# A change to a kernel

A Trainium2 kernel in raw Bass. Each change is traced through the code before it is run; then its result is given, and at the end why.

## The inputs

From the reference program:

~~~python
kernel_name = 'mk_gnn_preln_d1_gnn_r8_2a8192'
~~~

The reference program's inputs, by name, type and shape:

~~~text
x: float32 [12500, 256]
src: int32 [200000]
dst: int32 [200000]
edge_attr_32: float32 [200000, 32]
L0_gnn_W0: float32 [256, 256]
L0_gnn_a_src0: float32 [4, 64]
L0_gnn_a_dst0: float32 [4, 64]
L0_gnn_b0: float32 [256]
L0_gnn_W1: float32 [256, 256]
L0_gnn_a_src1: float32 [4, 64]
L0_gnn_a_dst1: float32 [4, 64]
L0_gnn_b1: float32 [256]
~~~

## The kernel

This version passes the check below. Parts that the changes do not touch are left out, as marked.

~~~python
from contextlib import ExitStack
import concourse.bass as bass
from concourse import mybir
ALU = mybir.AluOpType
ACT = mybir.ActivationFunctionType
AX = mybir.AxisListType
F32 = mybir.dt.float32
BF16 = mybir.dt.bfloat16
I32 = mybir.dt.int32
I16 = mybir.dt.int16
P = 128
BIG = 1.0e30
def wide(ap, axis, n):
    shape = list(ap.shape)
    return ap.unsqueeze(axis).broadcast_to(shape[:axis] + [n] + shape[axis:])
def two_layer_graph_attention(nc, x, src, dst, edge_attr, W0, a_src0, a_dst0, b0, W1, a_src1, a_dst1, b1, out):
    N, D = x.shape
    E = src.shape[0]
    H, C = a_src0.shape
    HC = H * C
    HW = C + 2
    ROW = H * HW
    KC = D // P
    SLOTS = 14
    CH = SLOTS * P
    CHUNKS = -(-E // CH)
    FULL = E // CH
    TAIL = E - FULL * CH
    NB = 4
    STEPS = -(-(CHUNKS + N // P) // (2 * NB)) * (2 * NB)
    HALF_STEPS = STEPS // 2
    NPAD = N + P
    CAP = 20000.0
    LEAST = 1.0e-30
    PARTS = [(0, 4), (4, 7), (7, 10), (10, SLOTS)]
    DVE_PARTS = 3
    assert CHUNKS == FULL + 1 and CHUNKS % NB == 0 and CHUNKS < P and D == HC and KC == 2 and N < CAP
    GROUP = 4
    GROUPS = N // (GROUP * P)
    REST = N - GROUPS * GROUP * P
    XB = 4
    TURNS = GROUPS // XB
    assert GROUPS % XB == 0 and P < REST <= 2 * P
    with ExitStack() as ctx:
        def sb(name, shape, dt=F32):
            return ctx.enter_context(nc.sbuf_tensor(name, shape, dt))
        def sem(name):
            return ctx.enter_context(nc.semaphore(name))
        def dram(name, shape, dt):
            return nc.dram_tensor(name, shape, dt, kind="Internal").ap()
        table = [dram("table0", [NPAD, ROW], F32), dram("table1", [NPAD, ROW], F32)]
        E_DST, E_FIRST, E_LAST, E_TURN, E_SRC = range(5)
        edges = dram("edges", [CHUNKS + 1, P, 5 * SLOTS], F32)
        dst_row = dram("dst_row", [CHUNKS + 1, CH], I16)
        M_A, M_B, M_X, M_Y = range(4)
        marks = dram("marks", [CHUNKS + 1, 4 * P], F32)
        act_pad = dram("act_pad", [NPAD, D], F32)
        bank = [ctx.enter_context(nc.psum_tensor(f"bank{i}", [P, 512], F32)) for i in range(8)]
        rows_all = sb("rows_all", [P, NB, SLOTS, ROW])
        G = [rows_all[:, u] for u in range(NB)]
        G4 = [g.rearrange("p t (h c) -> p t h c", h=H) for g in G]
        CR = CHUNKS + 1
        spare = rows_all[0:CR].rearrange("p u t c -> p (u t c)")
        edges_c = spare[:, 0:5 * CH].rearrange("c (p f t) -> c p f t", f=5, t=SLOTS)
        dst_c = spare[:, 5 * CH:6 * CH].bitcast(I32)
        src_c = spare[:, 6 * CH:7 * CH].bitcast(I32)
        cap_c = spare[:, 7 * CH:8 * CH]
        ident = sb("ident", [P, P])
        ones = sb("ones", [P, P])
        iota_i = sb("iota_i", [P, P], I32)
        iota_f = sb("iota_f", [P, P])
        node_i = sb("node_i", [P, 1], I32)
        node_f = sb("node_f", [P, 1])
# ... lines 74 to 100 left out
        F_BASE, F_HEIR, F_CHUNK, F_CLAMP = range(4)
        field = sb("field", [HALF_STEPS, 4, 2])
        steps = sb("steps", [P, 4, 2 * STEPS])
        T_CHUNK, T_BASE, T_CLAMP = range(3)
# ... lines 105 to 122 left out
        dloc = sb("dloc", [P, SLOTS])
        node = sb("node", [P, 1])
        onehot = [sb(f"onehot{k}", [P, SLOTS, P]) for k in range(2)]
# ... lines 126 to 128 left out
        PITCH = SLOTS + 1
# ... lines 130 to 134 left out
        RP = P + 3
        runs = sb("runs", [H, 2 * RP])
        carry = sb("carry", [H, 2, P])
# ... lines 138 to 142 left out
        logit = sb("logit", [P, 2, H, SLOTS])
        fall = sb("fall", [P, H, SLOTS])
        weight_1 = sb("weight_1", [P, H])
        weight_r = sb("weight_r", [P, H])
# ... lines 147 to 170 left out
        tail_y = sb("tail_y", [P, D])
        pad_ready, const_ready, cast_ready = sem("pad_ready"), sem("const_ready"), sem("cast_ready")
        w_landed, a_landed, bias_landed = sem("w_landed"), sem("a_landed"), sem("bias_landed")
        dst_landed, src_landed, base_landed = sem("dst_landed"), sem("src_landed"), sem("base_landed")
        base_ready, bases_done = sem("base_ready"), sem("bases_done")
        edges_ready, edges_stored = sem("edges_ready"), sem("edges_stored")
        wT_done, wT_copied, wa_done, w_ext_ready = sem("wT_done"), sem("wT_copied"), sem("wa_done"), sem("w_ext_ready")
        prep_step, edge_step = sem("prep_step"), sem("edge_step")
        steps_ready, fields_ready, fields_done = sem("steps_ready"), sem("fields_ready"), sem("fields_done")
        gathers_begun, aggr_begun, loads_begun = sem("gathers_begun"), sem("aggr_begun"), sem("loads_begun")
        stores_begun, carries_begun = sem("stores_begun"), sem("carries_begun")
        zero_stored = sem("zero_stored")
        tail_landed, tail_ready, tail_stored = sem("tail_landed"), sem("tail_ready"), sem("tail_stored")
        x_landed = [sem(f"x_landed{b}") for b in range(XB)]
        stats_done = [sem(f"stats_done{b}") for b in range(2)]
        mv_done = [sem(f"mv_done{b}") for b in range(2)]
        sdev_done = [sem(f"sdev_done{b}") for b in range(2)]
        rstd_done = [sem(f"rstd_done{b}") for b in range(2)]
        shift_done = [sem(f"shift_done{b}") for b in range(2)]
        normed = [sem(f"normed{b}") for b in range(2)]
        hnT_done = [sem(f"hnT_done{b}") for b in range(2)]
        hnT_copied = [sem(f"hnT_copied{b}") for b in range(2)]
        rows_done = [sem(f"rows_done{b}") for b in range(2)]
        rows_copied = [sem(f"rows_copied{b}") for b in range(2)]
        rows_stored = [sem(f"rows_stored{b}") for b in range(2)]
        step_sems = ("dloc_ready turn_ready node_ready onehotT_ready part0_ready rest_ready part1_ready parts_ready ad_done "
                     "value_ready ahead_ready behind_ready run_ready onehot_ready rowT_done prior_ready a_ready b_ready carry_ready "
                     "carryT_done of_node_ready known_ready reach_ready reached_ready max_ready pre_ready logit_ready fall_ready "
                     "w_ready wmax_ready act_weighted sum_done weight1_ready weightr_ready mmax_ready absent_ready emax_ready total_max_ready "
                     "self_z_ready old_z_ready max_z_ready node_l_ready node_d_ready no_old_ready old_max_ready least_max_ready share_ready old_part_ready own_part_ready "
                     "total_ready weight_ready inv_ready summed_ready mean_ready heir_ready old_done "
                     "act_ready actT_done actT_copied row_done row_copied y_ready").split()
        s = {n: sem(n) for n in step_sems}
        s["weighted"] = [sem(f"weighted{k}") for k in range(DVE_PARTS)]
        for n in "edge_landed mark_landed self_landed x2_landed landed".split():
            s[n] = [sem(f"{n}{u}") for u in range(NB)]
        s["dst_landed"] = [sem(f"dst_landed{k}") for k in range(2)]
        stored, act_stored = sem("stored"), sem("act_stored")
        from_one = [normed, hnT_done, rows_done, hnT_copied, rows_copied]
        block = ctx.enter_context(nc.Block())
        def group_rows(ap, q, size):
            return ap[bass.ds(q * (GROUP * P), size * P), :].rearrange("(t p) c -> p t c", p=P)
        class Group:
            def __init__(self, i, j):
                self.i, self.j = i, j
                self.q = i * XB + j
                self.xb, self.turn = j % XB, i + j // XB
                self.b, self.n = j % 2, i * (XB // 2) + j // 2
                self.last = isinstance(self.q, int) and self.q == GROUPS
                self.sizes = LAST if self.last else WHOLE
        class Step:
            def __init__(self, eng, L, r, rounds_, u, counts):
                self.L, self.u, self.r = L, u % NB, r
                self.eng, self.counts, self.at = eng, counts, u
                self.i = r + L * (rounds_ + 1) + u // NB if L else r + u // NB
                self.k = self.i * NB + self.u
                self.half = u % 2
            def done(self, back):
                at = self.at + NB + 1 - back
                if at not in self.counts:
                    value = self.k + (NB + 1 - back)
                    self.counts[at] = value if isinstance(value, int) else self.eng.snap(value)
                return self.counts[at]
            def landed(self, each):
                return self.i * each + each
# ... lines 236 to 238 left out
                def run(r, first, counts, n=4, skip=0):
                    body(*[None if j < skip or j >= n else Step(eng, L, r, rounds_, first + j, counts) for j in range(4)])
# ... lines 241 to 250 left out
        CONSTS, ALL_CONSTS = 10, 17
        WHOLE, LAST = [P] * GROUP, [P, REST - P]
        @block.sync
        def _(sp):
# ... lines 255 to 274 left out
            def load_group(g):
                if not g.last:
                    sp.dma_start(xg[g.xb][:], group_rows(x, g.q, GROUP)).then_inc(x_landed[g.xb], 16)
                else:
                    r = GROUPS * GROUP * P
                    sp.dma_start(xg[g.xb][:, 0, :], x[r:r + P, :]).then_inc(x_landed[g.xb], 16)
                    sp.dma_start(xg[g.xb][0:g.sizes[1], 1, :], x[r + P:N, :]).then_inc(x_landed[g.xb], 16)
# ... lines 282 to 292 left out
            for L in range(2):
                with nc.sync.Fori(0, rounds_ + 1) as r:
                    counts = {}
                    for u in range(NB):
                        t = Step(sp, L, r, rounds_, u, counts)
                        chunk = sp.value_load(steps_i[0:1, T_CHUNK, bass.ds(t.k, 1)], min_val=0, max_val=CHUNKS)
                        base = sp.value_load(steps_i[0:1, T_BASE, bass.ds(t.k, 1)], min_val=0, max_val=N)
                        sp.wait_ge(s["reach_ready"], t.done(4))
                        nc.sync.sem_inc(loads_begun, 1)
                        sp.dma_start(edge[u][:].rearrange("p f t -> p (f t)"),
# ... lines 303 to 317 left out
                        else:
                            sp.wait_ge(zero_stored, 16)
                            sp.wait_ge(rows_stored[0], 16 * (GROUPS // 2 + 2))
                            sp.wait_ge(rows_stored[1], 16 * (GROUPS // 2))
# ... lines 322 to 334 left out
        def _(pool):
            step = [0]
            def link(ins):
                step[0] += 1
                ins.then_inc(const_ready, 1)
                pool.wait_ge(const_ready, step[0])
# ... lines 341 to 360 left out
            link(nc.gpsimd.memset(zero[:], 0.0))
            pool.dma_start(table[0][N:NPAD, :], zero[:]).then_inc(zero_stored, 16)
            link(nc.gpsimd.memset(turn[:], -BIG))
            link(nc.gpsimd.memset(value[:], 0.0))
# ... lines 365 to 370 left out
            def then(ins):
                done[0] += 1
                ins.then_inc(edge_step, 1)
                pool.wait_ge(edge_step, done[0])
# ... lines 375 to 400 left out
            then(nc.gpsimd.tensor_tensor(m[:, M_Y, 0:P - 1], hi[:, 0:P - 1], lo[:, 1:P], ALU.subtract))
            nc.gpsimd.tensor_scalar(m[:], m[:], BIG, 1.0, ALU.mult, ALU.mult).then_inc(edges_ready, 1)
            def store_group(g):
                pool.wait_ge(rows_copied[g.b], g.n * GROUP + len(g.sizes) + 1)
                if not g.last:
                    pool.dma_start(group_rows(table[0], g.q, GROUP), row0[g.b][:]).then_inc(rows_stored[g.b], 16)
                else:
                    r = GROUPS * GROUP * P
                    pool.dma_start(table[0][r:r + P, :], row0[g.b][:, 0, :]).then_inc(rows_stored[g.b], 16)
                    pool.dma_start(table[0][r + P:N, :], row0[g.b][0:g.sizes[1], 1, :]).then_inc(rows_stored[g.b], 16)
# ... lines 411 to 417 left out
            for L in range(2):
# ... lines 419 to 424 left out
                with nc.gpsimd.Fori(0, rounds_ + 1) as r:
                    counts = {}
                    for u in range(NB):
                        t = Step(pool, L, r, rounds_, u, counts)
                        pool.wait_ge(s["sum_done"], t.done(4))
                        pool.wait_ge(s["edge_landed"][u], t.landed(16))
                        nc.gpsimd.sem_inc(gathers_begun, 1)
# ... lines 432 to 437 left out
        def _(act):
# ... lines 439 to 449 left out
            def norm_group(g):
                m = len(g.sizes)
                act.wait_ge(mv_done[g.b], g.n + 1)
                nc.scalar.activation(sdev[g.b][:, 0:m], mv[g.b][:, 0:m, 1], ACT.Sqrt, bias=eps[:, 0:1]).then_inc(sdev_done[g.b], 1)
                act.wait_ge(shift_done[g.b], g.n + 1)
                if not isinstance(g.q, int) or g.q > 1:
                    for k in range(2):
                        act.wait_ge(hnT_done[k], g.i * (XB // 2 * GROUP) + (g.j // 2 - 1) * GROUP + (g.b + 1) * GROUP // 2 + 1)
                for t, r in enumerate(g.sizes):
                    nc.scalar.activation(hn[g.b][0:r, t, :], xg[g.xb][0:r, t, :], ACT.Relu,
                                         bias=shift[g.b][0:r, t:t + 1], scale=rstd[g.b][0:r, t:t + 1]).then_inc(normed[g.b], 1)
            def move_rows(g):
                if not isinstance(g.n, int) or g.n > 0:
                    act.wait_ge(rows_stored[g.b], g.n * 16)
                for t, r in enumerate(g.sizes):
                    act.wait_ge(rows_done[t % 2], g.n * GROUP + g.b * GROUP // 2 + t // 2 + 1 + 1)
                    nc.scalar.activation(row0[g.b][0:r, t, :], bank[3 + t][0:r, 0:ROW], ACT.Identity).then_inc(rows_copied[g.b], 1)
# ... lines 467 to 480 left out
                    norm_group(Group(i, j + 1))
                    move_rows(Group(i, j))
            for j in range(XB):
                norm_group(Group(TURNS - 1, j + 1))
                move_rows(Group(TURNS - 1, j))
            move_rows(Group(TURNS, 0))
            act.wait_ge(steps_ready, 1)
            def weigh_last(t):
                t0, t1 = PARTS[DVE_PARTS]
                act.wait_ge(s["w_ready"], t.done(0))
                for j in range(t0, t1):
                    for h in range(H):
                        last = nc.scalar.activation(G4[t.u][:, j, h, 0:C], G4[t.u][:, j, h, 0:C], ACT.Copy,
                                                    scale=G4[t.u][:, j, h, C:C + 1])
                last.then_inc(s["act_weighted"], 1)
            def move_actT(t):
                if t.L == 0:
                    act.wait_ge(s["actT_done"], t.done(0))
                    act.wait_ge(s["row_done"], t.done(1))
                    nc.scalar.activation(act_oT[:], bank[6][:, 0:KC * P].rearrange("c (k n) -> c k n", n=P),
                                         ACT.Copy).then_inc(s["actT_copied"], 1)
            def shares(t):
                act.wait_ge(s["node_d_ready"], t.done(0))
                nc.scalar.activation(share[:], node_d[:], ACT.Exp).then_inc(s["share_ready"], 1)
                act.wait_ge(s["share_ready"], t.done(0))
                act.wait_ge(s["old_done"], t.done(0))
                act.wait_ge(s["total_ready"], t.done(1))
                for h in range(H):
                    last = nc.scalar.activation(old_part[:, h, :], bank[5][:, h * HW:h * HW + C + 1], ACT.Copy, scale=share[:, 1, h:h + 1])
                last.then_inc(s["old_part_ready"], 1)
                act.wait_ge(s["summed_ready"], t.done(1))
                for h in range(H):
                    last = nc.scalar.activation(own_part[:, h, :], self_row[t.u][:, h * HW:h * HW + C], ACT.Copy, scale=share[:, 0, h:h + 1])
                last.then_inc(s["own_part_ready"], 1)
            def exponentials(t):
                act.wait_ge(s["fall_ready"], t.done(0))
                nc.scalar.activation(G4[t.u][:, :, :, C].rearrange("p t h -> p h t"), fall[:], ACT.Exp).then_inc(s["w_ready"], 1)
            def gelu(t):
                act.wait_ge(s["mean_ready"], t.done(0))
                if t.L == 0:
                    act.wait_ge(s["actT_done"], t.done(2))
                else:
                    act.wait_ge(s["y_ready"], t.r * NB + t.at + 3)
                    act.wait_ge(act_stored, t.r * (NB * 16) + t.at * 16 + 16)
                nc.scalar.activation(act_o[t.half][:], mean_o[:], ACT.Gelu).then_inc(s["act_ready"], 1)
            def store(t):
                base = act.value_load(steps_i[0:1, T_BASE, bass.ds(t.k, 1)], min_val=0, max_val=N)
                if t.L == 0:
                    act.wait_ge(s["row_done"], t.done(0))
                    act.wait_ge(stored, t.k * 16 + 16)
                    nc.scalar.activation(row1[:], bank[7][:, 0:ROW], ACT.Copy).then_inc(s["row_copied"], 1)
                    act.wait_ge(s["row_copied"], t.done(0))
                    nc.scalar.sem_inc(stores_begun, 1)
                    act.dma_start(table[1][bass.ds(base, P), :], row1[:]).then_inc(stored, 16)
                else:
# ... lines 536 to 542 left out
                    nc.scalar.sem_inc(stores_begun, 1)
                    act.dma_start(act_pad[bass.ds(base, P), :], act_o[t.half][:]).then_inc(act_stored, 16)
            def act_body(earlier, before, now, after):
                if now:
# ... lines 547 to 559 left out
        def _(dve):
            step = [0]
            def link(ins):
                step[0] += 1
                ins.then_inc(prep_step, 1)
                dve.wait_ge(prep_step, step[0])
# ... lines 566 to 581 left out
            def find_windows():
                dve.wait_ge(bases_done, 1)
                dve.wait_ge(cast_ready, 1)
                link(nc.vector.tensor_copy(bases[:], bank[5][:, 0:CR]))
                link(nc.vector.tensor_tensor(gap[:], bases[:, 1:CR], bases[:, 0:CHUNKS], ALU.subtract))
                link(nc.vector.tensor_copy(gap_i[:], gap[:]))
                link(nc.vector.tensor_scalar(gap_i[:], gap_i[:], 7, None, ALU.arith_shift_right))
                link(nc.vector.tensor_copy(windows[:], gap_i[:]))
                link(nc.vector.tensor_scalar(windows[:], windows[:], 1.0, None, ALU.add))
                link(nc.vector.tensor_tensor_scan(upto[:], windows[:], windows[:], 0.0, ALU.add, ALU.bypass))
                link(nc.vector.tensor_tensor(prior[:], upto[:], windows[:], ALU.subtract))
# ... lines 593 to 636 left out
            def stats_group(g):
                dve.wait_ge(x_landed[g.xb], g.turn * 16 + 16 * (2 if g.last else 1))
                for t, r in enumerate(g.sizes):
                    last = nc.vector.bn_stats(stats[g.b][0:r, t, :], xg[g.xb][0:r, t, :])
                last.then_inc(stats_done[g.b], 1)
                dve.wait_ge(stats_done[g.b], g.n + 1)
                nc.vector.sem_inc(aggr_begun, 1)
                for t, r in enumerate(g.sizes):
                    last = nc.vector.bn_aggr(mv[g.b][0:r, t, :], stats[g.b][0:r, t, :])
                last.then_inc(mv_done[g.b], 1)
            def scales_group(g):
                dve.wait_ge(sdev_done[g.b], g.n + 1)
                m = len(g.sizes)
                nc.vector.reciprocal(rstd[g.b][:, 0:m], sdev[g.b][:, 0:m]).then_inc(rstd_done[g.b], 1)
                dve.wait_ge(rstd_done[g.b], g.n + 1)
                nc.vector.scalar_tensor_tensor(out=shift[g.b][:, 0:m], in0=mv[g.b][:, 0:m, 0], scalar=-1.0,
                                               in1=rstd[g.b][:, 0:m], op0=ALU.mult, op1=ALU.mult).then_inc(shift_done[g.b], 1)
            def copy_tile(g, t):
                k = t % 2
                done = g.n * GROUP + g.b * GROUP // 2 + t // 2
                dve.wait_ge(rows_done[k], done + 1)
                dve.wait_ge(hnT_done[k], done + 1 + 1)
                nc.vector.tensor_copy(hnT[k][:, :, 0:g.sizes[t]],
                                      bank[1 + k][:, 0:KC * P].rearrange("c (k n) -> c k n", n=P)[:, :, 0:g.sizes[t]]
                                      ).then_inc(hnT_copied[k], 1)
            def between(g, after):
                copy_tile(g, 0)
                stats_group(after)
                copy_tile(g, 1)
                scales_group(after)
                for t in range(2, GROUP):
                    copy_tile(g, t)
            stats_group(Group(0, 0))
            scales_group(Group(0, 0))
            with nc.vector.Fori(0, TURNS - 1) as i:
                for j in range(XB):
                    between(Group(i, j), Group(i, j + 1))
            for j in range(XB):
                between(Group(TURNS - 1, j), Group(TURNS - 1, j + 1))
            for t in range(len(LAST)):
                copy_tile(Group(TURNS, 0), t)
            dve.wait_ge(bias_landed, 32)
            def logits_of(u):
                return self_row[u][:].rearrange("p (h c) -> p c h", h=H)[:, C:HW, :]
            def one_hots_of_nodes(t):
                dve.wait_ge(s["edge_landed"][t.u], t.landed(16))
                dve.wait_ge(s["onehot_ready"], t.done(1))
                nc.vector.tensor_scalar(dloc[:], edge[t.u][:, E_DST, :], steps[:, F_BASE, bass.ds(t.k, 1)], None, ALU.subtract
                                        ).then_inc(s["dloc_ready"], 1)
                dve.wait_ge(s["onehotT_ready"], t.done(1))
                nc.vector.tensor_scalar(node[:], node_f[:], steps[:, F_BASE, bass.ds(t.k, 1)], None, ALU.add).then_inc(s["node_ready"], 1)
                dve.wait_ge(s["run_ready"], t.done(1))
                nc.vector.tensor_copy(turn[:, 0:H * PITCH].rearrange("p (h t) -> p h t", t=PITCH)[:, :, 1:SLOTS],
                                      wide(edge[t.u][:, E_TURN, 1:SLOTS], 1, H)).then_inc(s["turn_ready"], 1)
                dve.wait_ge(s["carry_ready"], t.done(1))
                nc.vector.tensor_copy(runs[:, 0:1], runs[:, P:P + 1]).then_inc(s["prior_ready"], 1)
                dve.wait_ge(s["dst_landed"][t.half], (t.i * 2 + t.u // 2) * 16 + 16)
                dve.wait_ge(s["node_ready"], t.done(0))
                dve.wait_ge(s["ad_done"], t.done(2))
                nc.vector.tensor_scalar(onehotT[t.half][:].rearrange("d t e -> d (t e)"), dst_b[t.half][:], node[:, 0:1], None, ALU.is_equal
                                        ).then_inc(s["onehotT_ready"], 1)
            def logit_parts(t):
                of = logits_of(t.u)
                dve.wait_ge(s["self_landed"][t.u], t.landed(16))
                dve.wait_ge(s["ad_done"], t.done(1))
                nc.vector.tensor_copy(logit_p[:, 0], of).then_inc(s["part0_ready"], 1)
                dve.wait_ge(s["part0_ready"], t.done(0))
                nc.vector.tensor_tensor(logit_r[:], of, logit_p[:, 0], ALU.subtract).then_inc(s["rest_ready"], 1)
                dve.wait_ge(s["rest_ready"], t.done(0))
                nc.vector.tensor_copy(logit_p[:, 1], logit_r[:]).then_inc(s["part1_ready"], 1)
                dve.wait_ge(s["part1_ready"], t.done(0))
                nc.vector.tensor_tensor(logit_p[:, 2], logit_r[:], logit_p[:, 1], ALU.subtract).then_inc(s["parts_ready"], 1)
            def weigh(t, part):
                t0, t1 = PARTS[part]
                if part == 0:
                    dve.wait_ge(s["w_ready"], t.done(0))
                    nc.vector.tensor_tensor(G4[t.u][:, :, :, C + 1].rearrange("p t h -> p h t"), G4[t.u][:, :, :, C].rearrange("p t h -> p h t"),
                                            value[:, 1, :, 0:SLOTS], ALU.mult).then_inc(s["wmax_ready"], 1)
                rows = G[t.u][:, t0:t1, :].rearrange("p t (h c) -> p (t h) c", h=H)
                nc.vector.tensor_tensor(rows[:, :, 0:C], rows[:, :, 0:C], rows[:, :, C:C + 1].broadcast_to([P, (t1 - t0) * H, C]), ALU.mult
                                        ).then_inc(s["weighted"][part], 1)
            def take_values(t):
                dve.wait_ge(s["landed"][t.u], t.landed(16 * SLOTS))
                dve.wait_ge(s["pre_ready"], t.done(1))
                nc.vector.tensor_copy(value[:, 0, :, 0:SLOTS], G4[t.u][:, :, :, C].rearrange("p t h -> p h t")).then_inc(s["value_ready"], 1)
            def scan_runs(t):
                flat = value[:, 0].rearrange("p h t -> p (h t)")
                size = H * PITCH
                dve.wait_ge(s["value_ready"], t.done(0))
                dve.wait_ge(s["turn_ready"], t.done(0))
                dve.wait_ge(s["rowT_done"], t.done(1))
                nc.vector.tensor_tensor_scan(ahead[:].rearrange("p h t -> p (h t)"), turn[:, 0:size], flat, 0.0, ALU.add, ALU.max
                                             ).then_inc(s["ahead_ready"], 1)
                nc.vector.tensor_tensor_scan(behind[:].rearrange("p h t -> p (h t)")[:, ::-1], turn[:, 1:size + 1][:, ::-1], flat[:, ::-1],
                                             0.0, ALU.add, ALU.max).then_inc(s["behind_ready"], 1)
            def one_hots_of_edges(t):
                dve.wait_ge(s["dloc_ready"], t.done(0))
                dve.wait_ge(s["sum_done"], t.done(2))
                nc.vector.tensor_tensor(onehot[t.half][:], wide(iota_f[:], 1, SLOTS), wide(dloc[:], 2, P), ALU.is_equal
                                        ).then_inc(s["onehot_ready"], 1)
            def run_maxima(t):
                dve.wait_ge(s["ahead_ready"], t.done(0))
                dve.wait_ge(s["behind_ready"], t.done(0))
                dve.wait_ge(s["known_ready"], t.done(1))
                nc.vector.tensor_tensor(run_max[:], ahead[:], behind[:], ALU.max).then_inc(s["run_ready"], 1)
            def scan_partitions(t):
                dve.wait_ge(s["mark_landed"][t.u], t.landed(16))
                dve.wait_ge(s["rowT_done"], t.done(0))
                dve.wait_ge(s["prior_ready"], t.done(0))
                nc.vector.tensor_tensor_scan(runs[:, 1:P + 1], mark[t.u][:, M_A, :], bank[1][0:H, 0:P], runs[:, 0:1], ALU.add, ALU.max
                                             ).then_inc(s["a_ready"], 1)
                nc.vector.tensor_tensor_scan(runs[:, RP - 1:RP - 1 + P][:, ::-1], mark[t.u][:, M_B, ::-1], bank[1][0:H, P:2 * P][:, ::-1],
                                             -BIG, ALU.add, ALU.max).then_inc(s["b_ready"], 1)
                dve.wait_ge(s["a_ready"], t.done(0))
                dve.wait_ge(s["b_ready"], t.done(0))
                dve.wait_ge(s["carryT_done"], t.done(1))
                nc.vector.tensor_tensor(carry[:], runs[:].rearrange("h (k g) -> h k g", k=2)[:, :, 0:P], mark[t.u][:, M_X:M_Y + 1, :], ALU.add
                                        ).then_inc(s["carry_ready"], 1)
            def node_shares(t):
                S = bank[3 + t.half][:, 0:ROW].rearrange("p (h c) -> p h c", h=H)
                own = logits_of(t.u)
                old = bank[5][:, 0:ROW].rearrange("p (h c) -> p h c", h=H)
                dve.wait_ge(s["old_done"], t.done(0))
                nc.vector.tensor_scalar(no_old[:], old[:, :, C], 0.0, -BIG, ALU.is_le, ALU.mult).then_inc(s["no_old_ready"], 1)
                dve.wait_ge(s["sum_done"], t.done(0))
                nc.vector.tensor_scalar(weight_1[:], S[:, :, C], LEAST, None, ALU.max).then_inc(s["weight1_ready"], 1)
                dve.wait_ge(s["no_old_ready"], t.done(0))
                nc.vector.tensor_tensor(old_max[:], old[:, :, C + 1], no_old[:], ALU.add).then_inc(s["old_max_ready"], 1)
                dve.wait_ge(s["weight1_ready"], t.done(0))
                nc.vector.reciprocal(weight_r[:], weight_1[:]).then_inc(s["weightr_ready"], 1)
                nc.vector.tensor_scalar(absent[:], S[:, :, C], LEAST, -BIG, ALU.is_lt, ALU.mult).then_inc(s["absent_ready"], 1)
                dve.wait_ge(s["weightr_ready"], t.done(0))
                nc.vector.tensor_tensor(mean_max[:], S[:, :, C + 1], weight_r[:], ALU.mult).then_inc(s["mmax_ready"], 1)
                dve.wait_ge(s["old_max_ready"], t.done(0))
                nc.vector.tensor_tensor(least_max[:], old_max[:], own[:, 0], ALU.max).then_inc(s["least_max_ready"], 1)
                dve.wait_ge(s["mmax_ready"], t.done(0))
                dve.wait_ge(s["absent_ready"], t.done(0))
                nc.vector.tensor_tensor(edge_max[:], mean_max[:], absent[:], ALU.add).then_inc(s["emax_ready"], 1)
                dve.wait_ge(s["node_l_ready"], t.done(1))
                nc.vector.tensor_tensor(node_z[:, 0], own[:, 0], own[:, 1], ALU.add).then_inc(s["self_z_ready"], 1)
                dve.wait_ge(s["emax_ready"], t.done(0))
                dve.wait_ge(s["least_max_ready"], t.done(0))
                nc.vector.tensor_tensor(total[:, :, C + 1], edge_max[:], least_max[:], ALU.max).then_inc(s["total_max_ready"], 1)
                nc.vector.tensor_tensor(node_z[:, 1], old_max[:], own[:, 1], ALU.add).then_inc(s["old_z_ready"], 1)
                dve.wait_ge(s["total_max_ready"], t.done(0))
                nc.vector.tensor_tensor(node_z[:, 2], total[:, :, C + 1], own[:, 1], ALU.add).then_inc(s["max_z_ready"], 1)
                dve.wait_ge(s["self_z_ready"], t.done(0))
                dve.wait_ge(s["old_z_ready"], t.done(0))
                dve.wait_ge(s["max_z_ready"], t.done(0))
                dve.wait_ge(s["node_d_ready"], t.done(1))
                nc.vector.scalar_tensor_tensor(out=node_l[:], in0=node_z[:], scalar=0.2, in1=node_z[:], op0=ALU.mult, op1=ALU.max
                                               ).then_inc(s["node_l_ready"], 1)
                dve.wait_ge(s["node_l_ready"], t.done(0))
                dve.wait_ge(s["share_ready"], t.done(1))
                nc.vector.tensor_tensor(node_d[:], node_l[:, 0:2], node_l[:, 2:3].broadcast_to([P, 2, H]), ALU.subtract).then_inc(s["node_d_ready"], 1)
            def logits_of_edges(t):
                dve.wait_ge(s["ad_done"], t.done(0))
                nc.vector.tensor_reduce(of_node[:].rearrange("p k h t -> p (k h) t"),
                                        bank[0][:, 0:SLOTS * 6 * H].rearrange("p (t q a) -> p a t q", q=3, a=2 * H),
                                        AX.X, ALU.add).then_inc(s["of_node_ready"], 1)
                dve.wait_ge(s["of_node_ready"], t.done(0))
                dve.wait_ge(s["run_ready"], t.done(0))
                nc.vector.tensor_tensor(known[:], run_max[:, :, 0:SLOTS], of_node[:, 0], ALU.max).then_inc(s["known_ready"], 1)
            def falls(t):
                dve.wait_ge(s["carryT_done"], t.done(0))
                nc.vector.tensor_tensor(reach[:], wide(edge[t.u][:, E_FIRST:E_LAST + 1, :], 2, H),
                                        wide(bank[2][:, 0:2 * H].rearrange("p (k h) -> p k h", k=2), 3, SLOTS), ALU.add
                                        ).then_inc(s["reach_ready"], 1)
                dve.wait_ge(s["reach_ready"], t.done(0))
                nc.vector.tensor_tensor(reached[:], reach[:, 0], reach[:, 1], ALU.max).then_inc(s["reached_ready"], 1)
                dve.wait_ge(s["reached_ready"], t.done(0))
                dve.wait_ge(s["known_ready"], t.done(0))
                dve.wait_ge(s["wmax_ready"], t.done(1))
                nc.vector.tensor_tensor(value[:, 1, :, 0:SLOTS], reached[:], known[:], ALU.max).then_inc(s["max_ready"], 1)
                dve.wait_ge(s["max_ready"], t.done(0))
                nc.vector.tensor_tensor(pre[:], value[:, :, :, 0:SLOTS], wide(of_node[:, 1], 1, 2), ALU.add).then_inc(s["pre_ready"], 1)
                dve.wait_ge(s["pre_ready"], t.done(0))
                nc.vector.scalar_tensor_tensor(out=logit[:], in0=pre[:], scalar=0.2, in1=pre[:], op0=ALU.mult, op1=ALU.max
                                               ).then_inc(s["logit_ready"], 1)
                dve.wait_ge(s["logit_ready"], t.done(0))
                dve.wait_ge(s["w_ready"], t.done(1))
                nc.vector.tensor_tensor(fall[:], logit[:, 0], logit[:, 1], ALU.subtract).then_inc(s["fall_ready"], 1)
            def node_means(t):
                S = bank[3 + t.half][:, 0:ROW].rearrange("p (h c) -> p h c", h=H)
                dve.wait_ge(s["old_part_ready"], t.done(0))
                nc.vector.tensor_tensor(total[:, :, 0:C + 1], old_part[:], S[:, :, 0:C + 1], ALU.add).then_inc(s["total_ready"], 1)
                nc.vector.tensor_scalar(heir[:, 0:1], node_f[:], steps[:, F_HEIR, bass.ds(t.k, 1)], None, ALU.is_equal).then_inc(s["heir_ready"], 1)
                dve.wait_ge(s["total_ready"], t.done(0))
                nc.vector.tensor_tensor(weight[:], total[:, :, C], share[:, 0], ALU.add).then_inc(s["weight_ready"], 1)
                dve.wait_ge(s["own_part_ready"], t.done(0))
                nc.vector.tensor_tensor(summed[:], total[:, :, 0:C], own_part[:], ALU.add).then_inc(s["summed_ready"], 1)
                dve.wait_ge(s["weight_ready"], t.done(0))
                nc.vector.reciprocal(inv[:], weight[:]).then_inc(s["inv_ready"], 1)
# ... lines 830 to 832 left out
                for h in range(H):
                    last = nc.vector.scalar_tensor_tensor(out=mean_o[:, h * C:(h + 1) * C], in0=summed[:, h, :], scalar=inv[:, h:h + 1],
                                                          in1=bias[:, t.L, h * C:(h + 1) * C], op0=ALU.mult, op1=ALU.add)
                last.then_inc(s["mean_ready"], 1)
            def residual(t):
                if t.L == 1:
                    dve.wait_ge(s["x2_landed"][t.u], t.r * 16 + (t.at // NB) * 16 + 16)
                    dve.wait_ge(s["act_ready"], t.done(0))
                    dve.wait_ge(stored, t.k * 16 + 16)
                    nc.vector.tensor_tensor(y_out[:], act_o[t.half][:], x_row[t.u][:], ALU.add).then_inc(s["y_ready"], 1)
            def dve_body(earlier, before, now, after):
                if after:
                    one_hots_of_nodes(after)
                    logit_parts(after)
                if now:
                    weigh(now, 0)
                if earlier:
                    residual(earlier)
                if after:
                    take_values(after)
                if now:
                    weigh(now, 1)
                if after:
                    scan_runs(after)
                if now:
                    weigh(now, 2)
                if after:
                    one_hots_of_edges(after)
                    run_maxima(after)
                    scan_partitions(after)
                if before:
                    node_shares(before)
                if after:
                    logits_of_edges(after)
                    falls(after)
                if before:
                    node_means(before)
            pipeline(nc.vector, dve_body)
            dve.wait_ge(tail_landed, 32)
            nc.vector.tensor_tensor(tail_y[:], tail_a[:], tail_x[:], ALU.add).then_inc(tail_ready, 1)
        @block.tensor
        def _(pe):
            pe.wait_ge(const_ready, CONSTS)
            pe.wait_ge(w_landed, 32)
            for L in range(2):
                for k in range(KC):
                    for j in range(KC):
                        last = nc.tensor.transpose(bank[1 + L][:, k * D + j * P:k * D + (j + 1) * P],
                                                   w_in[:, L, j, k * P:(k + 1) * P], ident[:])
                last.then_inc(wT_done, 1)
            pe.wait_ge(a_landed, 16 * 4 * H)
            pe.wait_ge(wT_copied, 2)
            for L in range(2):
                for j in range(KC):
                    for k in range(KC):
                        o0 = (L * KC + j) * 2 * H
                        last = nc.tensor.matmul(bank[0][:, o0:o0 + 2 * H], w_t[:, L, k, j * P:(j + 1) * P],
                                                a_blk[:, L, k, :], start=(k == 0), stop=(k == KC - 1))
            last.then_inc(wa_done, 1)
            pe.wait_ge(base_ready, 1)
            nc.tensor.matmul(bank[5][:, 0:CR], ones[0:1, :], base_f[:], start=True, stop=True).then_inc(bases_done, 1)
            pe.wait_ge(w_ext_ready, 1)
            pe.wait_ge(fields_ready, 1)
            for f in range(4):
                for j in range(2):
                    at = (f % 2) * STEPS + j * HALF_STEPS
                    last = nc.tensor.matmul(bank[7 * (1 - f // 2)][:, at:at + HALF_STEPS], field[:, f, j:j + 1].broadcast_to([HALF_STEPS, P]),
                                            ident[0:HALF_STEPS, 0:HALF_STEPS], start=True, stop=True)
            last.then_inc(fields_done, 1)
            def transpose_tile(g, t):
                k, r = t % 2, g.sizes[t]
                pe.wait_ge(hnT_copied[k], g.n * GROUP + g.b * GROUP // 2 + t // 2 + 1)
                pe.wait_ge(normed[g.b], g.n * GROUP + t + 1 + 1)
                for j in range(KC):
                    last = nc.tensor.transpose(bank[1 + k][:, j * P:j * P + r], hn[g.b][0:r, t, j * P:(j + 1) * P], ident[0:r, 0:r])
                last.then_inc(hnT_done[k], 1)
            def tile_rows(g, t):
                k, r = t % 2, g.sizes[t]
                if g.b == 0:
                    pe.wait_ge(rows_copied[1], g.n * GROUP + 1)
                else:
                    pe.wait_ge(rows_copied[0], g.n * GROUP + t + 1 + 1)
                pe.wait_ge(hnT_copied[k], g.n * GROUP + g.b * GROUP // 2 + t // 2 + 1 + 1)
                for j in range(KC):
                    last = nc.tensor.matmul(bank[3 + t][0:r, 0:ROW], hnT[k][:, j, 0:r], w_ext[:, 0, j, :],
                                            start=(j == 0), stop=(j == KC - 1))
                last.then_inc(rows_done[k], 1)
            def dense_group(g, after):
                for t in range(len(g.sizes)):
                    if t + 1 < len(g.sizes):
                        transpose_tile(g, t + 1)
                    elif after:
                        transpose_tile(after, 0)
                    tile_rows(g, t)
            transpose_tile(Group(0, 0), 0)
            with nc.tensor.Fori(0, TURNS) as i:
                for j in range(XB):
                    dense_group(Group(i, j), Group(i, j + 1))
# ... lines 931 to 934 left out
            def logits_to_edges(t):
                pe.wait_ge(s["onehotT_ready"], t.done(0))
                pe.wait_ge(s["parts_ready"], t.done(0))
                pe.wait_ge(s["of_node_ready"], t.done(1))
                w = 3 * 2 * H
                for j in range(SLOTS):
                    last = nc.tensor.matmul(bank[0][:, j * w:(j + 1) * w], onehotT[t.half][:, j, :],
                                            logit_p[:].rearrange("d q k h -> d (q k h)"), start=True, stop=True)
                last.then_inc(s["ad_done"], 1)
            def ends_to_rows(t):
                pe.wait_ge(s["ahead_ready"], t.done(0))
                pe.wait_ge(s["behind_ready"], t.done(0))
                pe.wait_ge(s["a_ready"], t.done(1))
                pe.wait_ge(s["b_ready"], t.done(1))
                nc.tensor.transpose(bank[1][0:H, 0:P], ahead[:, :, SLOTS - 1], ident[:])
                nc.tensor.transpose(bank[1][0:H, P:2 * P], behind[:, :, 0], ident[:]).then_inc(s["rowT_done"], 1)
            def carries_back(t):
                pe.wait_ge(s["carry_ready"], t.done(0))
                pe.wait_ge(s["reach_ready"], t.done(1))
                nc.tensor.sem_inc(carries_begun, 1)
                nc.tensor.transpose(bank[2][:, 0:H], carry[:, 0, :], ident[0:H, 0:H])
                nc.tensor.transpose(bank[2][:, H:2 * H], carry[:, 1, :], ident[0:H, 0:H]).then_inc(s["carryT_done"], 1)
            def sum_up(t, part):
                t0, t1 = PARTS[part]
                if part == 0:
                    pe.wait_ge(s["onehot_ready"], t.done(0))
                    pe.wait_ge(s["total_ready"], t.done(2))
                    pe.wait_ge(s["wmax_ready"], t.done(0))
                pe.wait_ge(s["act_weighted"] if part == DVE_PARTS else s["weighted"][part], t.done(0))
                for j in range(t0, t1):
                    last = nc.tensor.matmul(bank[3 + t.half][:, 0:ROW], onehot[t.half][:, j, :], G[t.u][:, j, :],
                                            start=(j == 0), stop=(j == SLOTS - 1))
                if part == DVE_PARTS:
                    last.then_inc(s["sum_done"], 1)
            def hand_over(t):
                pe.wait_ge(s["total_ready"], t.done(1))
                pe.wait_ge(s["heir_ready"], t.done(1))
                pe.wait_ge(s["old_part_ready"], t.done(1))
                nc.tensor.matmul(bank[5][:, 0:ROW], heir[:], total[:].rearrange("p h c -> p (h c)"), start=True, stop=True
                                 ).then_inc(s["old_done"], 1)
            def transpose_act(t):
                if t.L == 0:
                    pe.wait_ge(s["act_ready"], t.done(0))
                    pe.wait_ge(s["actT_copied"], t.done(1))
                    for j in range(KC):
                        last = nc.tensor.transpose(bank[6][:, j * P:(j + 1) * P], act_o[t.half][:, j * P:(j + 1) * P], ident[:])
                    last.then_inc(s["actT_done"], 1)
            def next_rows(t):
                if t.L == 0:
                    pe.wait_ge(s["actT_copied"], t.done(0))
                    pe.wait_ge(s["row_copied"], t.done(1))
                    for j in range(KC):
                        last = nc.tensor.matmul(bank[7][:, 0:ROW], act_oT[:, j, :], w_ext[:, 1, j, :],
                                                start=(j == 0), stop=(j == KC - 1))
                    last.then_inc(s["row_done"], 1)
# ... lines 990 to 1010 left out
_INS = ["x", "src", "dst", "edge_attr_32", "L0_gnn_W0", "L0_gnn_a_src0", "L0_gnn_a_dst0", "L0_gnn_b0",
        "L0_gnn_W1", "L0_gnn_a_src1", "L0_gnn_a_dst1", "L0_gnn_b1"]
_OUTS = [((12500, 256), "float32")]
def kernel(**inputs):
# ... lines 1015 to 1020 left out
    for name in _INS:
        a = _np.ascontiguousarray(inputs[name])
        arrays[f"in_{name}_dram"] = a
        args.append(nc.dram_tensor(f"in_{name}_dram", a.shape, _mybir.dt.from_np(a.dtype), kind="ExternalInput").ap())
    for i, (shape, dtype) in enumerate(_OUTS):
        dt = _mybir.dt.from_np(_np.dtype(dtype))
        args.append(nc.dram_tensor(f"out_{i}_dram", shape, dt, kind="ExternalOutput").ap())
# ... lines 1028 to 1032 left out
~~~

## The check

Each version is built for the chip and then run in the instruction-level simulator with its race detector on. The run must end, and the outputs must be finite and agree with the reference within bounds. A version can fail by a data race, a semaphore race, a deadlock, NaN or inf, wrong values, a read of memory that it has not written, or a refusal by the build. The simulator fills memory that was never written with NaN and refuses most reads of bytes that still belong to an earlier tile.

## Change 1, to the kernel above

~~~diff
--- before.py
+++ after.py
@@ -56,6 +56,9 @@
         marks = dram("marks", [CHUNKS + 1, 4 * P], F32)
         act_pad = dram("act_pad", [NPAD, D], F32)
         bank = [ctx.enter_context(nc.psum_tensor(f"bank{i}", [P, 512], F32)) for i in range(8)]
+        numbers = bank[1][:, 2 * P:3 * P]
+        carries = bank[1][:, 3 * P:3 * P + 2 * H]
+        edge_w = bank[2][:, 0:SLOTS * H]
         rows_all = sb("rows_all", [P, NB, SLOTS, ROW])
         G = [rows_all[:, u] for u in range(NB)]
         G4 = [g.rearrange("p t (h c) -> p t h c", h=H) for g in G]
@@ -179,7 +182,7 @@
         steps_ready, fields_ready, fields_done = sem("steps_ready"), sem("fields_ready"), sem("fields_done")
         gathers_begun, aggr_begun, loads_begun = sem("gathers_begun"), sem("aggr_begun"), sem("loads_begun")
         stores_begun, carries_begun = sem("stores_begun"), sem("carries_begun")
-        zero_stored = sem("zero_stored")
+        zero_stored, numbers_ready = sem("zero_stored"), sem("numbers_ready")
         tail_landed, tail_ready, tail_stored = sem("tail_landed"), sem("tail_ready"), sem("tail_stored")
         x_landed = [sem(f"x_landed{b}") for b in range(XB)]
         stats_done = [sem(f"stats_done{b}") for b in range(2)]
@@ -196,7 +199,7 @@
         step_sems = ("dloc_ready turn_ready node_ready onehotT_ready part0_ready rest_ready part1_ready parts_ready ad_done "
                      "value_ready ahead_ready behind_ready run_ready onehot_ready rowT_done prior_ready a_ready b_ready carry_ready "
                      "carryT_done of_node_ready known_ready reach_ready reached_ready max_ready pre_ready logit_ready fall_ready "
-                     "w_ready wmax_ready act_weighted sum_done weight1_ready weightr_ready mmax_ready absent_ready emax_ready total_max_ready "
+                     "w_ready wcol_ready wmax_ready act_weighted sum_done weight1_ready weightr_ready mmax_ready absent_ready emax_ready total_max_ready "
                      "self_z_ready old_z_ready max_z_ready node_l_ready node_d_ready no_old_ready old_max_ready least_max_ready share_ready old_part_ready own_part_ready "
                      "total_ready weight_ready inv_ready summed_ready mean_ready heir_ready old_done "
                      "act_ready actT_done actT_copied row_done row_copied y_ready").split()
@@ -487,7 +490,7 @@
             act.wait_ge(steps_ready, 1)
             def weigh_last(t):
                 t0, t1 = PARTS[DVE_PARTS]
-                act.wait_ge(s["w_ready"], t.done(0))
+                act.wait_ge(s["wcol_ready"], t.done(0))
                 for j in range(t0, t1):
                     for h in range(H):
                         last = nc.scalar.activation(G4[t.u][:, j, h, 0:C], G4[t.u][:, j, h, 0:C], ACT.Copy,
@@ -514,7 +517,9 @@
                 last.then_inc(s["own_part_ready"], 1)
             def exponentials(t):
                 act.wait_ge(s["fall_ready"], t.done(0))
-                nc.scalar.activation(G4[t.u][:, :, :, C].rearrange("p t h -> p h t"), fall[:], ACT.Exp).then_inc(s["w_ready"], 1)
+                nc.scalar.activation(edge_w.rearrange("p (t h) -> p h t", h=H), fall[:], ACT.Exp).then_inc(s["w_ready"], 1)
+                act.wait_ge(s["w_ready"], t.done(0))
+                nc.scalar.activation(G4[t.u][:, :, :, C], edge_w.rearrange("p (t h) -> p t h", h=H), ACT.Copy).then_inc(s["wcol_ready"], 1)
             def gelu(t):
                 act.wait_ge(s["mean_ready"], t.done(0))
                 if t.L == 0:
@@ -676,6 +681,8 @@
             for t in range(len(LAST)):
                 copy_tile(Group(TURNS, 0), t)
             dve.wait_ge(bias_landed, 32)
+            nc.vector.tensor_copy(numbers, iota_f[:]).then_inc(numbers_ready, 1)
+            dve.wait_ge(numbers_ready, 1)
             def logits_of(u):
                 return self_row[u][:].rearrange("p (h c) -> p c h", h=H)[:, C:HW, :]
             def one_hots_of_nodes(t):
@@ -709,11 +716,11 @@
             def weigh(t, part):
                 t0, t1 = PARTS[part]
                 if part == 0:
-                    dve.wait_ge(s["w_ready"], t.done(0))
-                    nc.vector.tensor_tensor(G4[t.u][:, :, :, C + 1].rearrange("p t h -> p h t"), G4[t.u][:, :, :, C].rearrange("p t h -> p h t"),
+                    dve.wait_ge(s["wcol_ready"], t.done(0))
+                    nc.vector.tensor_tensor(G4[t.u][:, :, :, C + 1].rearrange("p t h -> p h t"), edge_w.rearrange("p (t h) -> p h t", h=H),
                                             value[:, 1, :, 0:SLOTS], ALU.mult).then_inc(s["wmax_ready"], 1)
                 rows = G[t.u][:, t0:t1, :].rearrange("p t (h c) -> p (t h) c", h=H)
-                nc.vector.tensor_tensor(rows[:, :, 0:C], rows[:, :, 0:C], rows[:, :, C:C + 1].broadcast_to([P, (t1 - t0) * H, C]), ALU.mult
+                nc.vector.tensor_tensor(rows[:, :, 0:C], rows[:, :, 0:C], wide(edge_w[:, t0 * H:t1 * H], 2, C), ALU.mult
                                         ).then_inc(s["weighted"][part], 1)
             def take_values(t):
                 dve.wait_ge(s["landed"][t.u], t.landed(16 * SLOTS))
@@ -732,7 +739,7 @@
             def one_hots_of_edges(t):
                 dve.wait_ge(s["dloc_ready"], t.done(0))
                 dve.wait_ge(s["sum_done"], t.done(2))
-                nc.vector.tensor_tensor(onehot[t.half][:], wide(iota_f[:], 1, SLOTS), wide(dloc[:], 2, P), ALU.is_equal
+                nc.vector.tensor_tensor(onehot[t.half][:], wide(numbers, 1, SLOTS), wide(dloc[:], 2, P), ALU.is_equal
                                         ).then_inc(s["onehot_ready"], 1)
             def run_maxima(t):
                 dve.wait_ge(s["ahead_ready"], t.done(0))
@@ -800,7 +807,7 @@
             def falls(t):
                 dve.wait_ge(s["carryT_done"], t.done(0))
                 nc.vector.tensor_tensor(reach[:], wide(edge[t.u][:, E_FIRST:E_LAST + 1, :], 2, H),
-                                        wide(bank[2][:, 0:2 * H].rearrange("p (k h) -> p k h", k=2), 3, SLOTS), ALU.add
+                                        wide(carries.rearrange("p (k h) -> p k h", k=2), 3, SLOTS), ALU.add
                                         ).then_inc(s["reach_ready"], 1)
                 dve.wait_ge(s["reach_ready"], t.done(0))
                 nc.vector.tensor_tensor(reached[:], reach[:, 0], reach[:, 1], ALU.max).then_inc(s["reached_ready"], 1)
@@ -849,6 +856,7 @@
                 if earlier:
                     residual(earlier)
                 if after:
+                    one_hots_of_edges(after)
                     take_values(after)
                 if now:
                     weigh(now, 1)
@@ -857,7 +865,6 @@
                 if now:
                     weigh(now, 2)
                 if after:
-                    one_hots_of_edges(after)
                     run_maxima(after)
                     scan_partitions(after)
                 if before:
@@ -946,20 +953,23 @@
                 pe.wait_ge(s["behind_ready"], t.done(0))
                 pe.wait_ge(s["a_ready"], t.done(1))
                 pe.wait_ge(s["b_ready"], t.done(1))
+                pe.wait_ge(s["reach_ready"], t.done(1))
+                pe.wait_ge(s["onehot_ready"], t.done(0))
                 nc.tensor.transpose(bank[1][0:H, 0:P], ahead[:, :, SLOTS - 1], ident[:])
                 nc.tensor.transpose(bank[1][0:H, P:2 * P], behind[:, :, 0], ident[:]).then_inc(s["rowT_done"], 1)
             def carries_back(t):
                 pe.wait_ge(s["carry_ready"], t.done(0))
                 pe.wait_ge(s["reach_ready"], t.done(1))
                 nc.tensor.sem_inc(carries_begun, 1)
-                nc.tensor.transpose(bank[2][:, 0:H], carry[:, 0, :], ident[0:H, 0:H])
-                nc.tensor.transpose(bank[2][:, H:2 * H], carry[:, 1, :], ident[0:H, 0:H]).then_inc(s["carryT_done"], 1)
+                nc.tensor.transpose(carries[:, 0:H], carry[:, 0, :], ident[0:H, 0:H])
+                nc.tensor.transpose(carries[:, H:2 * H], carry[:, 1, :], ident[0:H, 0:H]).then_inc(s["carryT_done"], 1)
             def sum_up(t, part):
                 t0, t1 = PARTS[part]
                 if part == 0:
                     pe.wait_ge(s["onehot_ready"], t.done(0))
                     pe.wait_ge(s["total_ready"], t.done(2))
                     pe.wait_ge(s["wmax_ready"], t.done(0))
+                    pe.wait_ge(s["wcol_ready"], t.done(0))
                 pe.wait_ge(s["act_weighted"] if part == DVE_PARTS else s["weighted"][part], t.done(0))
                 for j in range(t0, t1):
                     last = nc.tensor.matmul(bank[3 + t.half][:, 0:ROW], onehot[t.half][:, j, :], G[t.u][:, j, :],
~~~

### Trace

1. Hunks in order.
- New names: `numbers` = bank 1 columns 256-383, `carries` = bank 1 from 384, `edge_w` = bank 2 from 0.
- New semaphores `numbers_ready` and `wcol_ready`.
- `weigh_last` waits `wcol_ready` in place of `w_ready`.
- `exponentials` writes `edge_w`, waits for itself, then copies into column C of `G4`.
- VectorE fills `numbers` once.
- `weigh` reads `edge_w`, and waits `wcol_ready`.
- `one_hots_of_edges` reads `numbers`.
- `falls` reads `carries`.
- `dve_body` moves `one_hots_of_edges(after)` ahead of `take_values(after)`.
- `ends_to_rows` gains waits on `reach_ready` and `onehot_ready`; `carries_back` writes `carries`; `sum_up` gains a wait on `wcol_ready`.

2. Shapes. `bank[0][:, 0:SLOTS * 6 * H]` must fit 512 columns, so 84H ≤ 512 and H ≤ 6. With H = 4, C = 64 and ROW = 264, `edge_w` is 56 columns and `carries` is 384-391. At any H ≤ 6 both fit one bank. `numbers` ends at 384, where `carries` starts, and the row transposes end at 256, so no columns overlap.

3. Layout of `edge_w`. The Exp writes it as "p (t h) -> p h t" from `fall` [P, H, SLOTS], so column t*H+h holds weight (t, h). The copy reads "p t h" into `G4[t.u][:, :, :, C]`, shape [P, 14, H]. The multiply uses `wide(edge_w[:, t0 * H:t1 * H], 2, C)`; part 1 with (4, 7) takes columns 16-27, shape [P, 12, 64], matching rows "p (t h) c". The values agree.

4. Operand legality. The Trainium skill's PSUM page says a VectorE instruction may take only one tensor from PSUM. The one-hot has `numbers` in PSUM and `dloc` in SBUF; `weigh` has `edge_w` with SBUF rows or `value`; `reach` has `carries` with `edge`. Each has one. Writes to PSUM are fp32, and ScalarE may read and write PSUM.

5. Does the next Exp overwrite `edge_w` while `weigh(now, 2)` still reads it? There is one buffer and no wait on `weighted`. Exp for step t+1 waits `fall_ready` of t+1. In `dve_body`, `falls(after)` stands behind `weigh(now, 0..2)` on VectorE. Between them `scan_partitions` waits for its own `a_ready` and `b_ready`, and `falls` waits `carryT_done`, `reach_ready`, `max_ready`, `logit_ready`. VectorE's queue is strict FIFO, and by the vector page the next operation does not start until the pipe empties unless it is unheld; the chain of completed dependent operations lies in between. The final `fall` cannot finish before the four multiplies: for step 0 followed by 1, Exp(1) needs fall(1), behind weigh(0, 2). Middle and last steps have the same distance.

6. Can ScalarE and VectorE meet in bank 2? Exp writes, ScalarE waits `w_ready`, copies, and increments `wcol_ready`. `weigh(t, 0)` waits `wcol_ready` at `t.done(0)`, so VectorE reads only after the copy. Parts 1 and 2 follow part 0. The next ScalarE access is the one of step 5. TensorE no longer touches bank 2 in the steps, and the dense phase's last `copy_tile` waited `hnT_done` and precedes everything here on VectorE. No meeting.

7. Column C of `G4`. Its old value is read by `take_values`, which precedes `fall_ready` through `value_ready`, the scans and `pre`. New readers: `weigh_last` waits `wcol_ready`, and `sum_up` part 0 waits it too. The gather that refills slot u waits `sum_done` at `t.done(4)`, which follows the matmuls that read the column. Every reader is covered.

8. `numbers` before first use. `nc.vector.tensor_copy(numbers, iota_f[:])` follows the last copy out of bank 1, and VectorE waits `numbers_ready` ≥ 1. Is `iota_f` written by then? Its writer is in left-out lines. VectorE waited `bases_done`, which TensorE raises after `const_ready` reached CONSTS; which constants that count covers is not shown.

Do transposes destroy it? By the PSUM page a first matmul clears bits over the bank, not data, and bytes not written keep their value. `numbers` is never accumulated onto. It survives all steps.

9. Bank 1, TensorE against VectorE, two neighbouring steps. VectorE reads for t: `numbers`, then both scans, then `reach`. TensorE writes for t: rows, then carries.
- Rows(t) wait `onehot_ready` done(0), so one-hot(t) has finished; `a_ready`, `b_ready` done(1), so scans(t-1) have; `reach_ready` done(1), so reach(t-1) has.
- The scans wait `rowT_done` done(0).
- Carries(t) wait `carry_ready` done(0), which follows both scans of t, and `reach_ready` done(1).
- `reach`(t) waits `carryT_done` done(0).
- One-hot(t+1) comes behind `falls(t)` on VectorE, hence after carries(t) landed; the next write, rows(t+1), waits for that one-hot.
Every pair in the bank alternates, including step 0, where done(1) refers to initial increments that the code also uses in `carries_back`.

10. Does the move of the one-hot create a cycle? It now waits `sum_done` done(2), step `before`, ahead of `take_values(after)`. That sum needs the weights of `before`, raised while it was `now`, plus `total_ready` two steps earlier. None needs this trip's later VectorE work. The rows of `after` need this one-hot, which does not depend on them. Where TensorE places `sum_up` is in the left-out `pe_body`; nothing printed closes a loop. `dloc` was written in `one_hots_of_nodes(after)` just before, and the next writer waits `onehot_ready` done(1). The buffer `onehot[half]` is guarded by the same `sum_done`.

11. Does the wait for `wcol_ready` hang? It is raised once per Exp, like `w_ready`, and waited at done(0), which is k+NB+1. That needs the same initial increments as its siblings. The name is added to `step_sems`, but the line giving those increments is left out; only a hand-written list there would break it. ScalarE's own wait on `w_ready` follows its increment directly, so it ends.

12. Weighing. The riskiest new access is the PE/VectorE sharing of bank 1, closed by `pe.wait_ge(s["onehot_ready"], t.done(0))` with the `reach_ready` wait. The single `edge_w` buffer is closed by `fall_ready` standing behind the four multiplies. What remains is the unseen initial counts and TensorE order. The forecast is a pass.

Verdict before the run: it passes the check (chance of passing: 84 in 100).

### Result

The version passed the check. It also gave the right result on a Trainium2 chip.

## Why change 1 passed

A near version failed with a data race:

~~~text
PsumBankConflict: PSUM bank conflict (core 0): DVE READ(bank2) and the earlier Activation READ(bank2) both use PSUM bank 2, partitions 0-31, and nothing orders them: the earlier instruction is Activation instruction #248 and engine DVE is only synchronized with Activation instructions through #247.
Prior Instruction I-1742 : ACT Activation wait:S[w_ready]>=5 out=[dt.float32@rows_all_set+64:[[14784, 128], [66, 56]]] in=[dt.float32@bank2_set:[[512, 128], [1, 56]], 0, 1, 0] func=ActivationFunctionType.Copy  update:S[wcol_ready]++1
[cut]
~~~

From that version to this one:

~~~diff
--- before.py
+++ after.py
@@ -717,5 +717,5 @@
                 t0, t1 = PARTS[part]
                 if part == 0:
-                    dve.wait_ge(s["w_ready"], t.done(0))
+                    dve.wait_ge(s["wcol_ready"], t.done(0))
                     nc.vector.tensor_tensor(G4[t.u][:, :, :, C + 1].rearrange("p t h -> p h t"), edge_w.rearrange("p (t h) -> p h t", h=H),
                                             value[:, 1, :, 0:SLOTS], ALU.mult).then_inc(s["wmax_ready"], 1)
~~~

One place that breaks easily is bank 2, now shared by ScalarE and VectorE. `exponentials` touches it twice: the Exp writes `edge_w` and raises `w_ready`, then an `ACT.Copy` reads `edge_w` into column C of `G4` and raises `wcol_ready`. VectorE's `weigh` also reads `edge_w`. The line that keeps them apart is `dve.wait_ge(s["wcol_ready"], t.done(0))` in part 0; parts 1 and 2 stand behind it on VectorE.

The near version waited `w_ready` there, which orders VectorE after the Exp only. Its message names that gap: a DVE read of bank2 against Activation instruction #248, with DVE synchronized only through #247. The prior instruction printed is the copy, which waits `S[w_ready]>=5` and updates `wcol_ready`. The DVE instruction is not named; it is likely the part-0 multiply with `value`.

The deciding rule stands in the message and in the Trainium skill's PSUM page: two engines may not access one bank in the same partitions at once, and two reads collide as well. The near version was not run on a chip as far as is printed; the page's measurements say such reads mostly return wrong data.

The next Exp waits `fall_ready`, raised on VectorE behind all four multiplies. In the earlier kernel the weights lay in SBUF, so this bank meeting did not exist.

The trace in hindsight. The forecast was right. Step 6 decided it: VectorE reads only after the copy, because `weigh(t, 0)` waits `wcol_ready`. The near version's message bears that out. 

The message confirms the shapes assumed in step 2: stride 66 gives C = 64, 56 columns over 14 slots give H = 4, and 14784 = 4 × 14 × 264. It also fits step 11's done(0) = 5 for step 0.

Step 12 ranked the bank 1 sharing as the riskiest; the near version shows bank 2 failing when one wait is weakened. Steps 8, 10 and 11 rested partly on left-out lines for `iota_f`, `pe_body` and the initial increments; the pass settles those doubts for the simulated run.

To carry over. When a change moves an intermediate into PSUM, list each engine's every access to that bank, reads included, and check that the other engine waits for the last of them rather than for the write that made the data ready.
